# A change to a kernel

A Trainium2 kernel in raw Bass. Each change is traced through the code before it is run; then its result is given, and at the end why.

## The inputs

The reference program's inputs, by name, type and shape:

~~~text
x: float32 [16, 100, 512]
ctx_2048: float32 [16, 361, 512]
mask_BxS2_ik0: int32 [16, 361]
L0_xattn_ln1_w: float32 [512]
L0_xattn_ln1_b: float32 [512]
L0_xattn_ln2_w: float32 [512]
L0_xattn_ln2_b: float32 [512]
L0_xattn_maa_x: float32 [512]
L0_xattn_maa_w: float32 [512]
L0_xattn_maa_k: float32 [512]
L0_xattn_maa_v: float32 [512]
L0_xattn_maa_r: float32 [512]
L0_xattn_maa_g: float32 [512]
L0_xattn_maa_w1: float32 [512, 160]
L0_xattn_maa_w2: float32 [5, 32, 512]
L0_xattn_time_decay: float32 [512]
L0_xattn_decay_w1: float32 [512, 64]
L0_xattn_decay_w2: float32 [64, 512]
L0_xattn_faaaa: float32 [32, 16, 1]
L0_xattn_Wr: float32 [512, 512]
L0_xattn_Wk: float32 [512, 512]
L0_xattn_Wv: float32 [512, 512]
L0_xattn_Wg: float32 [512, 512]
L0_xattn_Wo: float32 [512, 512]
L0_xattn_gn_w: float32 [512]
L0_xattn_gn_b: float32 [512]
L0_xattn_fmaa_k: float32 [512]
L0_xattn_fmaa_r: float32 [512]
L0_xattn_fWk: float32 [512, 512]
L0_xattn_fWr: float32 [512, 512]
L0_xattn_fWv: float32 [512, 512]
L1_xattn_q_w: float32 [512, 512]
L1_xattn_q_b: float32 [512]
L1_xattn_kv_w: float32 [512, 1024]
L1_xattn_kv_b: float32 [1024]
L1_xattn_out_w: float32 [512, 512]
L1_xattn_out_b: float32 [512]
L1_xattn_postnorm_w: float32 [512]
L1_xattn_mlp_w1: float32 [512, 2048]
L1_xattn_mlp_b1: float32 [2048]
L1_xattn_mlp_w2: float32 [2048, 512]
L1_xattn_mlp_b2: float32 [512]
~~~

## The kernel

This version passes the check below. Parts that the changes do not touch are left out, as marked.

~~~python
from contextlib import ExitStack
import numpy as np
import concourse.bass as bass
from concourse import mybir
F32 = mybir.dt.float32
F32R = mybir.dt.float32r
I32 = mybir.dt.int32
ALU = mybir.AluOpType
ACT = mybir.ActivationFunctionType
P = 128
SEQS, LEN, C = 16, 100, 512
CTX = 361
CT = C // P
# ... lines 14 to 16 left out
TOK = SEQS * LEN
# ... lines 18 to 21 left out
AH, AD = 16, 32
KEYS = CTX + LEN
KT_N = 4
KT_W = 116
KPAD = KT_N * KT_W
FF = 4 * C
FT = FF // P
# ... lines 29 to 38 left out
PAIR = 2 * AH
T_LAG, HI_LAG, LO_LAG, PV_LAG = 2, 3, 3, 4
DRAIN = 7
W_CHUNKS = 4
# ... lines 43 to 49 stand in the diff
class Signal:
    def __init__(self, nc, ctx, name, per=1):
        self.sem, self.per = ctx.enter_context(nc.semaphore(name)), per
    def at(self, turn, k=None):
        k = self.per if k is None else k
        return turn * self.per + k
# ... lines 56 to 58 left out
    def at(self, word):
        self.word = word
# ... lines 61 to 72 left out
class Results:
# ... lines 74 to 78 left out
    def bank(self, key):
# ... lines 80 to 96 left out
def rwkv_perceiver(nc, xT, ctxT, mask, edgeT, s0T, vecs, w_mix1, w_mix2, w_dec1, w_dec2, w_kvrg,
                   w_off, w_q, w_kv, w_out, w_mlp1, w_mlp2, heads, heads_sum, heads_back, out):
    with ExitStack() as ctx:
        mem = Memory(nc)
        sb = mem.lay
        vec = sb("vec", [P, NVEC])
# ... lines 103 to 105 left out
        pick = heads_sb[:, 2 * P:6 * P].rearrange("p (i n) -> p i n", i=4)
# ... lines 107 to 111 left out
        one = sb("one", [P, 1])
# ... lines 113 to 116 left out
        def tile_ct(name, words=GT, dt=F32):
            return sb(name, [P, CT, words], dt)
# ... lines 119 to 160 left out
        pick_r = sb("pick_r", [P, 4, P], F32R)
        mem.at(phase_at)
        w_o = sb("w_o", [P, CT, C])
        b_at = mem.word
        mask_i = [sb(f"mask_i{p}", [P, CTX], I32) for p in range(2)]
        row_max, row_inv = (sb(n, [P, AH]) for n in ("row_max", "row_inv"))
        row_sum = [sb(f"row_sum{p}", [P, AH]) for p in range(2)]
        assert mem.word <= half_1_at
        mem.at(half_1_at)
        w_k, w_v = (mem.split(n, [P, CT, C]) for n in ("w_kk", "w_vv"))
# ... lines 171 to 180 stand in the diff
        o_tok = sb("o_tok", [P, C])
        o_T = tile_ct("o_T", LEN)
        mem.at(b_at)
        w_1 = [mem.split(f"w_1{c}", [P, CT, C]) for c in range(W_CHUNKS)]
        w_2 = [mem.split(f"w_2{c}", [P, FT // W_CHUNKS, C]) for c in range(W_CHUNKS)]
        attn = tile_ct("attn")
        square_c = attn
        res_in, res_out, mid = (tile_ct(n) for n in ("res_in", "res_out", "mid"))
# ... lines 189 to 195 left out
        q_mid = nc.dram_tensor("q_mid", [CT, P, TOK], F32, kind="Internal").ap()
        o_mid = nc.dram_tensor("o_mid", [CT, P, TOK], F32, kind="Internal").ap()
        ps_all = ctx.enter_context(nc.psum_tensor("ps_all", [P, 8, 512], F32))
        bank = [ps_all[:, i, :] for i in range(8)]
        ps_v = ps_all[:, 0:4, 0:GT]
        def vcol(name, ct):
            i = VECS.index(name) * CT + ct
# ... lines 203 to 208 stand in the diff
            return dram[:, :, bass.ds(g * GT, GT)].rearrange("c p n -> p c n")
        def sig(name, per=1):
            return Signal(nc, ctx, name, per)
# ... lines 212 to 218 stand in the diff
            eng.wait_ge(weights_in[n].sem, weights_due[phase, n])
        kvrg_hi, kvrg_lo = sig("kvrg_hi", 4), sig("kvrg_lo", 4)
# ... lines 221 to 242 left out
        readers |= {("mix", j, ct): (mix_scaled, n * CT + ct + 1) for n, j in enumerate(MIX_ORDER) for ct in range(CT)}
        readers |= {("k", ct): (k_ready, ct + 1) for ct in range(CT)} | {("v", ct): (v_ready, ct + 1) for ct in range(CT)}
# ... lines 245 to 251 stand in the diff
        start_state = sig("start_state", UNITS)
        outer_ready = sig("outer_ready", UNITS)
# ... lines 254 to 294 left out
        r1 = Results(nc, ctx, "r1_", bank[0:3], readers)
        readers = {(n, ct): (done, ct + 1) for n, done in (("fr", rr_ready), ("fk", relu_ready), ("fv", ff_ready), ("q", q_ready))
                   for ct in range(CT)}
# ... lines 298 to 312 stand in the diff
        t_full = sig("t_full", 2 * AH)
        pT_hi_set = sig("pT_hi_set", 2 * AH)
        pT_ready = sig("pT_ready", 2 * AH)
        pv_done = sig("pv_done", 2 * AH)
# ... lines 317 to 343 left out
        def runs(x, first):
            return x < PAIR and (x >= 0 or not first)
        block = ctx.enter_context(nc.Block())
        def rows(w):
            return w.rearrange("(c p) n -> p c n", p=P)
# ... lines 349 to 355 left out
        def _(sp):
# ... lines 357 to 398 left out
            def load_x3(g):
                sp.wait_ge(ext3_ready.sem, ext3_ready.at(g, 0))
                sp.dma_start(x_in3, group_cols(xT, g)).then_inc(x3_in.sem, 16)
                sp.dma_start(edge3, edgeT[bass.ds(g, 1), :, 0].rearrange("o p c b -> (o p) c b")).then_inc(x3_in.sem, 16)
# ... lines 403 to 405 left out
            def store_q(g):
                sp.wait_ge(q_ready.sem, q_ready.at(g))
                sp.dma_start(group_cols(q_mid, g), q_out).then_inc(q_stored.sem, 16)
            def load_h(b):
                sp.dma_start(h_raw[:, :, 0:CTX], ctxT[bass.ds(b, 1)].rearrange("o c p n -> (o p) c n")).then_inc(h_in.sem, 16)
                sp.dma_start(h_raw[:, :, CTX:KEYS], x_mid[:, :, bass.ds(b * LEN, LEN)].rearrange("c p n -> p c n")).then_inc(h_in.sem, 16)
# ... lines 412 to 423 left out
            sp.dma_start(w_k[2], rows(w_kv[0])).then_inc(weights_in[0].sem, 16)
            sp.dma_start(w_v[2], rows(w_kv[1])).then_inc(weights_in[1].sem, 16)
            sp.wait_ge(x3_stored.sem, 16 * (GROUPS - 1))
            load_h(0)
            store_x3(GROUPS - 1)
            store_q(GROUPS - 1)
# ... lines 430 to 442 stand in the diff
            def pair_io(i, first, last):
                for p in range(2):
                    if not last:
                        sp.wait_ge(h_lo_set.sem, h_lo_set.at(i, p + 2))
                        load_h(i * 2 + p + 2)
                    if p == 1 or not first:
# ... lines 449 to 454 stand in the diff
                pair_io(i, False, False)
            pair_io(PAIRS - 1, False, True)
            store_o(SEQS - 1, PAIRS, 0)
            sp.wait_ge(o_stored.sem, 16 * SEQS)
            sp.dma_start(attn, group_cols(o_mid, 0)).then_inc(attn_in.sem, 16)
            sp.dma_start(res_in, group_cols(x_mid, 0)).then_inc(attn_in.sem, 16)
            for c in range(W_CHUNKS):
                sp.dma_start(w_1[c][2], rows(w_mlp1)[:, :, c * C:(c + 1) * C]).then_inc(weights_in[2 * c].sem, 16)
                sp.dma_start(w_2[c][2], rows(w_mlp2)[:, c * CT:(c + 1) * CT, :]).then_inc(weights_in[2 * c + 1].sem, 16)
# ... lines 464 to 478 left out
        def _(pe):
            mm = nc.tensor.matmul
            pe.wait_ge(consts_set.sem, consts_set.per)
            def exact(ps, weights, moving, first, last):
                mm(ps, weights[0], moving[0], start=first, stop=False)
                mm(ps, weights[1], moving[0], start=False, stop=False)
                return mm(ps, weights[0], moving[1], start=False, stop=last)
            def project(res, g, key, w, ct, src):
                ps = res.claim(pe, g, key)
                cols = slice(ct * P, (ct + 1) * P)
# ... lines 489 to 501 left out
            def projections(g, first, last_group):
# ... lines 503 to 511 left out
                for j in MIX_ORDER:
                    rows_j = slice(MIXR * (j % 4), MIXR * (j % 4) + MIXR)
                    w, t = (mix2a_s, mix_t4_s) if j < 4 else (mix2b_s, mix_t1_s)
                    for ct in range(CT):
                        ps = ra.claim(pe, g, ("mix", j, ct))
                        cols = slice(ct * P, (ct + 1) * P)
# ... lines 518 to 543 left out
            projections(0, True, False)
            with pe.Fori(1, GROUPS - 1) as g:
                projections(g, False, False)
# ... lines 547 to 553 stand in the diff
                    if q == 0:
                        pe.wait_ge(v_lo_set.sem, v_lo_set.at(g, ct + 1))
                    if u > 0 or not first:
                        pe.wait_ge(outer_ready.sem, outer_ready.at(g, u))
                    for i in range(4):
                        rows_i = slice(32 * i, 32 * i + 32)
                        mm(ps_v[:, i, :], pick_r[rows_i, q, :], v_hi2[ct % 2][rows_i, :], start=True, stop=False)
                        last = mm(ps_v[:, i, :], pick_r[rows_i, q, :], v_lo2[ct % 2][rows_i, :], start=False, stop=True)
                    last.then_inc(vals_full.sem, 1)
                    if q == 1:
# ... lines 564 to 566 left out
                        mm(bank[6 + ct % 2][:, 0:GT], block_ones, rk2[:, ct % 2, :], start=True, stop=True).then_inc(bonus_full.sem, 1)
# ... lines 568 to 658 left out
                channel_mixing(g, g + 1)
            channel_mixing(GROUPS - 1, None)
            pe.wait_ge(q_ready.sem, CT * GROUPS)
# ... lines 662 to 680 stand in the diff
                make_kv(0, 0, n, (0, 1, 2, 3))
# ... lines 682 to 695 stand in the diff
                if runs(x, first):
                    pe.wait_ge(p_ready.sem, p_ready.at(i, x + 1))
                    if x >= 2 or not first:
                        pe.wait_ge(pT_ready.sem, pT_ready.at(i, x - 1))
                    for k in range(KT_N):
                        done = nc.tensor.transpose(bank[2 + x % 2][0:KT_W, k * LEN:(k + 1) * LEN], probs[x % 4][0:LEN, k * KT_W:(k + 1) * KT_W], ident[0:LEN, 0:LEN])
                    done.then_inc(t_full.sem, 1)
                x = t - PV_LAG
                if runs(x, first):
# ... lines 705 to 711 stand in the diff
                        pe.wait_ge(oT_ready.sem, oT_ready.at(i, b))
                    ps = bank[5 - h_x // (AH // 2)][0:LEN, h_x % (AH // 2) * 2 * AD:(h_x % (AH // 2) + 1) * 2 * AD]
                    for k in range(KT_N):
                        mm(ps, pT_hi[x % 4][0:KT_W, k, :], v_all[b % 2][0:KT_W, k, h_x].rearrange("p s d -> p (s d)"), start=k == 0, stop=False)
                        done = mm(ps[:, 0:AD], pT_lo[x % 4][0:KT_W, k, :], v_all[b % 2][0:KT_W, k, h_x, 0, :], start=False, stop=k == KT_N - 1)
                    done.then_inc(pv_done.sem, 1)
                if h == 5 and runs((p - 1) * AH, first):
                    pe.wait_ge(o_ready.sem, o_ready.at(i, p))
                    for ct in range(CT):
                        done = nc.tensor.transpose(bank[4][:, ct * LEN:(ct + 1) * LEN], o_tok[0:LEN, ct * P:(ct + 1) * P], ident[0:LEN, 0:LEN])
                    done.then_inc(oT_full.sem, 1)
            for t in range(PAIR):
                attend(0, t, True, False)
            with pe.Fori(1, PAIRS - 1) as i:
                for t in range(PAIR):
# ... lines 727 to 733 stand in the diff
                for ct in range(CT):
                    ps = rf.claim(pe, g, ("o", ct))
                    for kt in range(CT):
                        last = mm(ps[:, 0:GT], w_o[:, kt, ct * P:(ct + 1) * P], attn[:, kt, :], start=kt == 0, stop=kt == CT - 1)
# ... lines 738 to 744 left out
            def mlp(g, first, last_group):
                pe.wait_ge(mid_lo_set.sem, mid_lo_set.at(g))
                for f in range(FT + 2):
                    if f < FT:
                        c, cols = f // CT, slice(f % CT * P, (f % CT + 1) * P)
# ... lines 750 to 756 left out
                    if f >= 2:
# ... lines 758 to 761 left out
                        for ct in range(CT):
                            if e == 0:
                                pe.wait_ge(out_ready.sem, out_ready.at(g, 0))
                            cols = slice(ct * P, (ct + 1) * P)
# ... lines 766 to 779 left out
        def _(act):
# ... lines 781 to 790 left out
            def affine_1(g):
# ... lines 792 to 794 left out
                for ct in range(CT):
                    af(ext[:, ct, :, 1:LEN + 1], by_seq(xa[:, ct, :]), ACT.Identity,
                       bias=vcol("ln1_b", ct), scale=vcol("ln1_w", ct)).then_inc(ext_ready.sem, 1)
# ... lines 798 to 801 left out
            def projections(g, first, last_group):
# ... lines 803 to 806 left out
                for n, t in enumerate((mix_t4_s, mix_t1_s)):
                    act.wait_ge(mix_rank.sem, mix_rank.at(g, n + 1))
                    af(t[0], t[2], ACT.Copy).then_inc(mix_t_hi.sem, 1)
                for n in range(MIX - 1):
                    if first:
                        await_weights(act, "kvrg", n)
                        af(w_kvrg_s[n][0], w_kvrg_s[n][2], ACT.Copy).then_inc(kvrg_hi.sem, 1)
                    act.wait_ge(mixed_ready.sem, mixed_ready.at(g, n + 1))
                    af(mixed_s[n][0], mixed_s[n][2], ACT.Copy).then_inc(mixed_hi.sem, 1)
# ... lines 816 to 827 left out
                for ct in range(CT):
                    ps = ra.take(act, g, ("dec2", ct))
                    af(mixed_w[:, ct, :], ps[:, 0:GT], ACT.Exp, bias=vcol("time_decay", ct)).then_inc(dec_exp.sem, 1)
# ... lines 831 to 839 left out
            for w in (mix2a_s, mix2b_s):
                af(w[0], w[2], ACT.Copy).then_inc(mix2_hi.sem, 1)
            projections(0, True, False)
            with act.Fori(1, GROUPS - 1) as g:
# ... lines 844 to 850 stand in the diff
                af(v_hi2[ct % 2], rec_in[ct][:, 1, :], ACT.Copy).then_inc(v_hi_set.sem, 1)
            def recurrence(g, u, first, last):
# ... lines 853 to 856 left out
                af(ring[u % RING].rearrange("p j (b l) -> p j b l", b=GB)[:, :, :, 0], s0_in[ct][:, q], ACT.Copy).then_inc(start_state.sem, 1)
# ... lines 858 to 867 left out
            for n in range(5):
                await_weights(act, "off", n)
                af(w_off_s[n][0], w_off_s[n][2], ACT.Copy).then_inc(off_hi.sem, 1)
# ... lines 871 to 874 left out
            def channel_mixing(g, n):
# ... lines 876 to 905 left out
                if g is not None:
                    act.wait_ge(x3_ready.sem, x3_ready.at(g))
                    af(kk_s[0], x3_raw, ACT.Copy).then_inc(x3_hi_set.sem, 1)
# ... lines 909 to 911 left out
                if g is not None:
                    act.wait_ge(q_stored.sem, 16 * g)
                    for ct in (0, 1):
                        ps = r2.take(act, g, ("q", ct))
                        af(q_out[:, ct, :], ps[:, 0:GT], ACT.Identity, bias=vcol("q_b", ct)).then_inc(q_ready.sem, 1)
                if n is not None:
                    ps = r1.take(act, n, "var2")
                    af(std, ps[:, 0:GT], ACT.Sqrt, bias=eps[:, 0:1]).then_inc(std3.sem, 1)
                if g is not None:
                    for ct in (2, 3):
                        ps = r2.take(act, g, ("q", ct))
                        af(q_out[:, ct, :], ps[:, 0:GT], ACT.Identity, bias=vcol("q_b", ct)).then_inc(q_ready.sem, 1)
                if n is not None:
                    act.wait_ge(xk_ready.sem, xk_ready.at(n, 0))
                    af(ext3[:, :, :, 0], edge3, ACT.Copy).then_inc(ext3_ready.sem, 1)
                    for ct in range(CT):
                        act.wait_ge(normed3.sem, normed3.at(n, ct + 1))
                        af(ext3[:, ct, :, 1:LEN + 1], by_seq(x_in3[:, ct, :]), ACT.Identity,
                           bias=vcol("ln2_b", ct), scale=vcol("ln2_w", ct)).then_inc(ext3_ready.sem, 1)
                    for m, (x_s, ready) in enumerate(((xr_s, xr_ready), (xk_s, xk_ready))):
                        for ct in range(CT):
                            act.wait_ge(ready.sem, ready.at(n, ct + 1))
                            af(x_s[0][:, ct, :], x_s[2][:, ct, :], ACT.Copy).then_inc(xrk_hi.sem, 1)
# ... lines 935 to 938 left out
            def split_h(i, p, used):
                act.wait_ge(h_in.sem, 64 * i + 32 * p + 32)
# ... lines 941 to 956 stand in the diff
                if runs(x, first):
                    act.wait_ge(t_full.sem, t_full.at(i, x + 1))
                    if x >= 4 or not first:
                        act.wait_ge(pv_done.sem, pv_done.at(i, x - 3))
                    af(pT_hi[x % 4][0:KT_W, :, :], bank[2 + x % 2][0:KT_W, 0:KT_N * LEN].rearrange("p (k n) -> p k n", k=KT_N), ACT.Copy).then_inc(pT_hi_set.sem, 1)
                x = t - 1
                if runs(x, first):
                    b, h_x = divmod(x, AH)
# ... lines 965 to 974 stand in the diff
                    split_q(i + p, 1 - p, s_full.at(i, p * AH))
                if h == 6 and runs((p - 1) * AH, first):
# ... lines 977 to 979 left out
                    for ct in range(CT):
                        done = af(o_T[:, ct, :], bank[4][:, ct * LEN:(ct + 1) * LEN], ACT.Identity, bias=vcol("v_b", ct))
                    done.then_inc(oT_ready.sem, 1)
# ... lines 983 to 990 stand in the diff
            with act.Fori(1, PAIRS - 1) as i:
                for t in range(PAIR):
                    attend(i, t, False, False)
            for t in range(PAIR + DRAIN):
                attend(PAIRS - 1, t, False, True)
            act.wait_ge(o_stored.sem, 16 * SEQS)
# ... lines 997 to 999 left out
            def root_c(g):
                ps = rf.take(act, g, "ms")
                af(std, ps[:, 0:GT], ACT.Sqrt, bias=eps[:, 1:2]).then_inc(cstd_ready.sem, 1)
            def high_w(n):
                c = n // 2
                w = w_1[c] if n % 2 == 0 else w_2[c]
                await_weights(act, "mlp", n)
                af(w[0], w[2], ACT.Copy).then_inc(mlp_w_hi.sem, 1)
            def high_mid(g):
                act.wait_ge(mid_ready.sem, mid_ready.at(g))
                act.wait_ge(hid_full.sem, hid_full.at(g, 0))
                af(mid_hi, mid, ACT.Copy).then_inc(mid_hi_set.sem, 1)
            def mlp(g, first, last_group):
                for f in range(FT):
# ... lines 1014 to 1018 left out
                    af(hid[f % 4], bank[4 + f % 2][:, 0:GT], ACT.Gelu_apprx_tanh, bias=bias1(f)).then_inc(hid_ready.sem, 1)
# ... lines 1020 to 1033 left out
        def _(pool):
            tt = nc.gpsimd.tensor_tensor
            with pool.Fori(0, GROUPS) as g:
                for n in range(MIX):
                    pool.wait_ge(mix_scaled.sem, mix_scaled.at(g, (n + 1) * CT))
                    m = (mixed_s[n][2] if n < MIX - 1 else mixed_w).rearrange("p c (b l) -> p c b l", b=GB)
                    tt(m, m, ext[:, :, :, 1:LEN + 1], ALU.add).then_inc(mixed_ready.sem, 1)
            def low_v(g, ct):
                pool.wait_ge(v_hi_set.sem, v_hi_set.at(g, ct + 1))
                tt(v_lo2[ct % 2], rec_in[ct][:, 1, :], v_hi2[ct % 2].bitcast(F32), ALU.subtract).then_inc(v_lo_set.sem, 1)
            def recurrence(g, last):
                for u in range(UNITS):
# ... lines 1046 to 1051 left out
                    tt(ring[u % RING], ring[u % RING], spread(rec_in[ct][:, 2, :], 1, 4), ALU.mult).then_inc(weighed.sem, 1)
            low_v(0, 0)
            with pool.Fori(0, GROUPS - 1) as g:
                recurrence(g, False)
            recurrence(GROUPS - 1, True)
            with pool.Fori(0, GROUPS) as g:
# ... lines 1058 to 1081 stand in the diff
                    pool.wait_ge(hid_used.sem, hid_used.at(g, max(f - 3, 0)))
                    tt(hid_hi[f % 4], hid[f % 4], one.broadcast_to([P, GT]), ALU.mult).then_inc(hid_hi_set.sem, 1)
        @block.vector
        def _(dve):
# ... lines 1086 to 1091 left out
            def token_shift(dst, src, done):
                v.tensor_tensor(dst.rearrange("p c (b l) -> p c b l", b=GB), src[:, :, :, 0:LEN], src[:, :, :, 1:LEN + 1], ALU.subtract).then_inc(done.sem, 1)
            def mix_in(dst, moved, src, w, done):
                for ct in range(CT):
                    v.scalar_tensor_tensor(by_seq(dst[:, ct, :]), by_seq(moved[:, ct, :]), vcol(w, ct), src[:, ct, :, 1:LEN + 1],
                                           ALU.mult, ALU.add).then_inc(done.sem, 1)
            def centre_1(g):
                dve.wait_ge(mean_full.sem, mean_full.at(g))
                v.tensor_tensor(xa, xa, spread(bank[7][:, 0:GT], 1, CT), ALU.subtract).then_inc(centred_ready.sem, 1)
# ... lines 1101 to 1109 left out
            def low_mixed(g, n):
                dve.wait_ge(mixed_hi.sem, mixed_hi.at(g, n + 1))
                v.tensor_tensor(mixed_s[n][1], mixed_s[n][2], mixed_s[n][0].bitcast(F32), ALU.subtract).then_inc(mixed_lo.sem, 1)
            def projections(g, first, last_group):
                for n, t in enumerate((mix_t4_s, mix_t1_s)):
                    dve.wait_ge(mix_t_hi.sem, mix_t_hi.at(g, n + 1))
                    v.tensor_tensor(t[1], t[2], t[0].bitcast(F32), ALU.subtract).then_inc(mix_t_lo.sem, 1)
# ... lines 1117 to 1189 left out
            def channel_mixing(g, n):
# ... lines 1191 to 1231 left out
                if n is not None:
# ... lines 1233 to 1238 left out
                    v.tensor_tensor(x_in3, x2, spread(ps[:, 0:GT], 1, CT), ALU.subtract).then_inc(centred3.sem, 1)
# ... lines 1240 to 1247 left out
                    def mix3(x_s, ct, w, done):
                        v.scalar_tensor_tensor(by_seq(x_s[2][:, ct, :]), by_seq(shift3[:, ct, :]), vcol(w, ct), ext3[:, ct, :, 1:LEN + 1],
                                               ALU.mult, ALU.add).then_inc(done.sem, 1)
                    def low3(x_s, m, ct):
                        dve.wait_ge(xrk_hi.sem, xrk_hi.at(n, m * CT + ct + 1))
                        v.tensor_tensor(x_s[1][:, ct, :], x_s[2][:, ct, :], x_s[0][:, ct, :].bitcast(F32), ALU.subtract).then_inc(xrk_lo.sem, 1)
                    for ct in range(CT):
                        dve.wait_ge(ext3_ready.sem, ext3_ready.at(n, ct + 2))
                        v.tensor_tensor(by_seq(shift3[:, ct, :]), ext3[:, ct, :, 0:LEN], ext3[:, ct, :, 1:LEN + 1], ALU.subtract).then_inc(shift3_ready.sem, 1)
# ... lines 1257 to 1270 left out
            v.memset(h_raw[:, :, KEYS:KPAD], 0.0).then_inc(pads_set.sem, 1)
            for p in range(2):
                v.memset(mask_f[p][:, CTX:KPAD], 0.0).then_inc(pads_set.sem, 1)
# ... lines 1274 to 1292 stand in the diff
                if t < PAIR:
                    dve.wait_ge(s_full.sem, s_full.at(i, t + 1))
# ... lines 1295 to 1299 left out
                    v.tensor_tensor_reduce(out=probs[t % 4][0:LEN, 0:KEYS], in0=bank[t % 2][0:LEN, 0:KEYS], in1=mask_f[p][0:LEN, 0:KEYS],
                                           scale=-1.0 / AD, scalar=3.0e38, op0=ALU.add, op1=ALU.min,
                                           accum_out=row_max[0:LEN, h:h + 1]).then_inc(s_masked.sem, 1)
                if h == 12 and t < PAIR:
                    if p > 0 or not first:
                        dve.wait_ge(oT_full.sem, oT_full.at(i, p))
                    dve.wait_ge(pv_done.sem, pv_done.at(i, t - PV_LAG))
                    sum_heads(0, i, p * 2 + 1)
                if h == 4 and runs((p - 1) * AH, first):
                    dve.wait_ge(pv_done.sem, pv_done.at(i, p * AH))
# ... lines 1310 to 1312 left out
                    heads_o = o_tok[0:LEN, :].rearrange("p (h d) -> p h d", h=AH)
                    v.tensor_tensor(heads_o, heads_o, spread(row_inv[0:LEN, :], 2, AD), ALU.mult).then_inc(o_ready.sem, 1)
                x = t - LO_LAG
                if runs(x, first):
# ... lines 1317 to 1326 stand in the diff
                    dve.wait_ge(p_ready.sem, p_ready.at(i, p * AH))
                    v.reciprocal(row_inv[0:LEN, :], row_sum[(p - 1) % 2][0:LEN, :]).then_inc(inv_ready.sem, 1)
            def sum_heads(half, i, k):
                parts = bank[5 - half][0:LEN, :].rearrange("p (h s d) -> p h s d", h=AH // 2, s=2)
                dst = o_tok[0:LEN, half * C // 2:(half + 1) * C // 2].rearrange("p (h d) -> p h d", h=AH // 2)
                v.tensor_copy(dst, parts[:, :, 0, :]).then_inc(o_copied.sem, 1)
                dve.wait_ge(o_copied.sem, o_copied.at(i, k))
                v.tensor_tensor(dst, dst, parts[:, :, 1, :], ALU.add).then_inc(o_summed.sem, 1)
# ... lines 1335 to 1342 left out
            dve.wait_ge(o_stored.sem, 16 * SEQS)
            def residual(g):
                dve.wait_ge(attn_in.sem, 32 * g + 32)
                for ct in range(CT):
                    ps = rf.take(dve, g, ("o", ct))
                    v.scalar_tensor_tensor(mid[:, ct, :], ps[:, 0:GT], vcol("out_b", ct), res_in[:, ct, :], ALU.add, ALU.add).then_inc(resid_ready.sem, 1)
            def norm_c(g):
# ... lines 1350 to 1352 left out
                for ct in range(CT):
                    v.scalar_tensor_tensor(mid[:, ct, :], mid[:, ct, :], vcol("postnorm_w", ct), rstd, ALU.mult, ALU.mult).then_inc(mid_ready.sem, 1)
            def low_mid(g):
                dve.wait_ge(mid_hi_set.sem, mid_hi_set.at(g))
                v.tensor_tensor(mid_lo, mid, mid_hi.bitcast(F32), ALU.subtract).then_inc(mid_lo_set.sem, 1)
            def mlp(g, first, last_group):
# ... lines 1359 to 1383 left out
def head_constants():
    row = np.arange(P)
    head, chan = row % HPT, row // HPT
    same = (head[:, None] == head[None, :]).astype(np.float32)
    pick = (same[:, None, :] * (chan[:, None, None] % 4 == np.arange(4)[None, :, None])).astype(np.float32)
# ... lines 1389 to 1392 left out
    for ct in range(CT):
# ... lines 1394 to 1396 left out
def kernel(**inputs):
# ... lines 1398 to 1401 left out
    l1 = {k[len("L1_xattn_"):]: v for k, v in a.items() if k.startswith("L1_")}
    def channels(x):
        return x.transpose(2, 0, 1).reshape(CT, P, -1)
    def tiles(x):
        return x.reshape(-1, P).T
    ctx = a["ctx_2048"]
    kv_w = l1["kv_w"].reshape(C, C, 2)
    kv_b = l1["kv_b"].reshape(C, 2)
    def by_row(x, axis):
        x = np.moveaxis(x, axis, 0)
        x = x.reshape(CT, HPT, RS, -1).transpose(0, 2, 1, 3).reshape(x.shape)
        return np.moveaxis(x, 0, axis)
    named = {**l0, **l1, "k_b": kv_b[:, 0], "v_b": kv_b[:, 1], "faaaa": l0["faaaa"].reshape(C)}
# ... lines 1415 to 1417 left out
    s0 = ctx[:, 2:2 + RS].reshape(GROUPS, GB, CT, HPT, RS, 4, 4).transpose(0, 4, 3, 2, 6, 5, 1).reshape(GROUPS, P, CT, QUADS, 4, GB)
    edge = ctx[:, 0:2].reshape(GROUPS, GB, 2, CT, P).transpose(0, 4, 2, 3, 1)
# ... lines 1420 to 1426 stand in the diff
        "w_off": np.stack([by_row(l0["Wo"].T, 0)] + [l0[n].T for n in ("fWr", "fWk", "fWv")]),
        "w_q": l1["q_w"], "w_kv": kv_w.transpose(2, 0, 1), "w_out": l1["out_w"],
        "w_mlp1": l1["mlp_w1"], "w_mlp2": l1["mlp_w2"],
        "heads": heads, "heads_sum": heads_sum, "heads_back": heads_back,
    }
    arrays = {k: np.ascontiguousarray(v) for k, v in arrays.items()}
# ... lines 1433 to 1439 left out
~~~

## The check

Each version is built for the chip and then run in the instruction-level simulator with its race detector on. The run must end, and the outputs must be finite and agree with the reference within bounds. A version can fail by a data race, a semaphore race, a deadlock, NaN or inf, wrong values, a read of memory that it has not written, or a refusal by the build. The simulator fills memory that was never written with NaN and refuses most reads of bytes that still belong to an earlier tile.

## Change 1, to the kernel above

~~~diff
--- before.py
+++ after.py
@@ -43,7 +43,7 @@
 VECS = ["ln1_w", "ln1_b", "ln2_w", "ln2_b", "maa_x", "maa_w", "maa_k", "maa_v", "maa_r", "maa_g",
         "time_decay", "faaaa", "gn_w", "gn_b", "fmaa_k", "fmaa_r", "q_b", "k_b", "v_b", "out_b",
         "postnorm_w", "mlp_b2"]
-NVEC = len(VECS) * CT + FT
+NVEC = len(VECS) * CT + FT + AH
 def spread(ap, axis, n):
     a = ap.unsqueeze(axis)
     return a.broadcast_to(list(a.shape[:axis]) + [n] + list(a.shape[axis + 1:]))
@@ -171,10 +171,11 @@
         h_raw = tile_ct("h_raw", KPAD)
         assert mem.word <= half_2_at
         mem.at(half_2_at)
-        h_hi, h_lo, kT_hi, kT_lo = ([tile_ct(f"{n}{p}", KPAD, F32R) for p in range(2)] for n in ("h_hi", "h_lo", "kT_hi", "kT_lo"))
+        h_hi, h_lo = ([tile_ct(f"{n}{p}", KPAD, F32R) for p in range(2)] for n in ("h_hi", "h_lo"))
+        k_stack = sb("k_stack", [3 * AD, AH, KPAD], F32R)
         v_all = [sb(f"v_all{p}", [P, KT_N, AH, 2, AD], F32R) for p in range(2)]
-        q_raw = [tile_ct(f"q_raw{p}", LEN) for p in range(2)]
-        q_hi, q_lo = ([tile_ct(f"{n}{p}", LEN, F32R) for p in range(2)] for n in ("q_hi", "q_lo"))
+        q_raw = sb("q_raw", [3 * AD, AH, LEN])
+        q_stack = [sb(f"q_stack{p}", [3 * AD, AH, LEN], F32R) for p in range(2)]
         mask_f = [sb(f"mask_f{p}", [P, KPAD]) for p in range(2)]
         probs = [sb(f"probs{t}", [P, KPAD]) for t in range(4)]
         pT_hi, pT_lo = ([sb(f"{n}{t}", [P, KT_N, LEN], F32R) for t in range(4)] for n in ("pT_hi", "pT_lo"))
@@ -203,6 +204,8 @@
             return vec[:, i:i + 1]
         def bias1(m):
             return vec[:, len(VECS) * CT + m:len(VECS) * CT + m + 1]
+        def k_bias(h):
+            return vec[0:AD, NVEC - AH + h:NVEC - AH + h + 1]
         def by_seq(ap):
             return ap.rearrange("p (b l) -> p b l", b=GB)
         def group_cols(dram, g):
@@ -212,7 +215,7 @@
         loaded = sig("loaded")
         weights_in = [sig(f"weights_in{n}") for n in range(2 * W_CHUNKS)]
         weights_due = {}
-        for phase, number in (("kvrg", 4), ("off", 5), ("kv", 2), ("mlp", 2 * W_CHUNKS)):
+        for phase, number in (("kvrg", 4), ("off", 5), ("kv", 3), ("mlp", 2 * W_CHUNKS)):
             for n in range(number):
                 weights_due[phase, n] = 16 + sum(16 for other, m in weights_due if m == n)
         def await_weights(eng, phase, n):
@@ -245,7 +248,6 @@
         readers |= {"dec1": (dec_rank, 1)} | {("r", ct): (r_ready, ct + 1) for ct in range(CT)}
         readers |= {("dec2", ct): (dec_exp, ct + 1) for ct in range(CT)} | {("g", ct): (g_ready, ct + 1) for ct in range(CT)}
         ra = Results(nc, ctx, "ra", bank[0:5], readers)
-        pick_set = sig("pick_set")
         tile_in = [sig(f"tile_in{ct}") for ct in range(CT)]
         v_hi_set, v_lo_set = sig("v_hi_set", CT), sig("v_lo_set", CT)
         vals_full = sig("vals_full", UNITS)
@@ -298,15 +300,14 @@
         r2 = Results(nc, ctx, "r2_", bank[3:7], readers)
         kv_w_hi = sig("kv_w_hi", 2)
         kv_w_lo = sig("kv_w_lo", 2)
-        o_w_in = sig("o_w_in")
         pads_set = sig("pads_set", 7)
         h_in = sig("h_in")
         q_in = [sig(f"q_in{p}") for p in range(2)]
         h_hi_set, h_lo_set, q_hi_set, q_lo_set = (sig(n, 2) for n in ("h_hi_set", "h_lo_set", "q_hi_set", "q_lo_set"))
         mask_ready = sig("mask_ready", 2)
         kv_full = sig("kv_full", 16)
-        kv_hi_set = sig("kv_hi_set", 16)
-        kv_done = sig("kv_done", 16)
+        v_hi_ready, v_done = sig("v_hi_ready", 2 * KT_N), sig("v_done", 2 * KT_N)
+        k_hi_ready, k_done = sig("k_hi_ready", 2 * AH), sig("k_done", 2 * AH)
         s_full = sig("s_full", 2 * AH)
         s_masked = sig("s_masked", 2 * AH)
         p_ready = sig("p_ready", 2 * AH)
@@ -430,13 +431,16 @@
             sp.wait_ge(x3_stored.sem, 16 * GROUPS)
             sp.wait_ge(q_stored.sem, 16 * GROUPS)
             def load_q(b, p):
-                sp.dma_start(q_raw[p], q_mid[:, :, bass.ds(b * LEN, LEN)].rearrange("c p n -> p c n")).then_inc(q_in[p].sem, 16)
+                by_head = q_mid.rearrange("c p n -> (c p) n").rearrange("(h r) n -> r h n", r=AD)
+                for m in range(3):
+                    sp.dma_start(q_raw[m * AD:(m + 1) * AD], by_head[:, :, bass.ds(b * LEN, LEN)]).then_inc(q_in[p].sem, 16)
                 sp.dma_start(mask_i[p][0:LEN, :], mask[bass.ds(b, 1), :].broadcast_to([LEN, CTX])).then_inc(q_in[p].sem, 16)
             load_q(0, 0)
+            sp.wait_ge(q_lo_set.sem, 1)
             load_q(1, 1)
             sp.wait_ge(h_lo_set.sem, 1)
             load_h(1)
-            sp.dma_start(w_o, rows(w_out)).then_inc(o_w_in.sem, 16)
+            sp.dma_start(w_o, rows(w_out)).then_inc(weights_in[2].sem, 16)
             def store_o(b, turn, k):
                 sp.wait_ge(oT_ready.sem, oT_ready.at(turn, k))
                 sp.dma_start(o_mid[:, :, bass.ds(b * LEN, LEN)].rearrange("c p n -> p c n"), o_T).then_inc(o_stored.sem, 16)
@@ -449,6 +453,7 @@
                         store_o(i * 2 + p - 1, i, p)
                     if not last:
                         sp.wait_ge(s_full.sem, s_full.at(i, (p + 1) * AH))
+                        sp.wait_ge(q_lo_set.sem, q_lo_set.at(i, p + 2))
                         load_q(i * 2 + p + 2, p)
             pair_io(0, True, False)
             with sp.Fori(1, PAIRS - 1) as i:
@@ -547,7 +552,6 @@
             projections(GROUPS - 1, False, True)
             pe.wait_ge(w_ready.sem, w_ready.at(GROUPS - 1))
             pe.wait_ge(g_ready.sem, g_ready.at(GROUPS - 1))
-            pe.wait_ge(pick_set.sem, 1)
             def recurrence(g, u, first):
                 if u < UNITS:
                     ct, q = divmod(u, QUADS)
@@ -662,19 +666,23 @@
             pe.wait_ge(kv_w_lo.sem, kv_w_lo.per)
             pe.wait_ge(pads_set.sem, pads_set.per)
             def make_kv(i, p, n, kts):
+                m = n // 2
                 if kts[0] == 0:
-                    pe.wait_ge(kv_done.sem, kv_done.at(i, max(p * 8 + n - 1, 0)))
+                    if n % 2 == 1:
+                        pe.wait_ge(v_done.sem, v_done.at(i, p * KT_N + m))
+                    else:
+                        pe.wait_ge(k_done.sem, k_done.at(i, p * AH + 4 * m))
                     if n == 0:
                         pe.wait_ge(h_lo_set.sem, h_lo_set.at(i, p + 1))
                 ps = bank[6 + n % 2]
                 for kt in kts:
                     h = (h_hi[p][:, kt, :], h_lo[p][:, kt, :])
-                    if n < CT:
-                        cols = slice(n * P, (n + 1) * P)
+                    if n % 2 == 1:
+                        cols = slice(m * KT_W, (m + 1) * KT_W)
+                        last = exact(ps[0:KT_W, :], (h[0][:, cols], h[1][:, cols]), (w_v[0][:, kt, :], w_v[1][:, kt, :]), kt == 0, kt == CT - 1)
+                    else:
+                        cols = slice(m * P, (m + 1) * P)
                         last = exact(ps[:, 0:KPAD], (w_k[0][:, kt, cols], w_k[1][:, kt, cols]), h, kt == 0, kt == CT - 1)
-                    else:
-                        cols = slice((n - CT) * KT_W, (n - CT + 1) * KT_W)
-                        last = exact(ps[0:KT_W, :], (h[0][:, cols], h[1][:, cols]), (w_v[0][:, kt, :], w_v[1][:, kt, :]), kt == 0, kt == CT - 1)
                 if kts[-1] == CT - 1:
                     last.then_inc(kv_full.sem, 1)
             for n in range(8):
@@ -682,14 +690,12 @@
             def attend(i, t, first, last):
                 p, h = divmod(t, AH)
                 if t < PAIR:
+                    pe.wait_ge(k_done.sem, k_done.at(i, t + 1))
                     if h == 0:
-                        pe.wait_ge(kv_done.sem, kv_done.at(i, p * 8 + CT))
                         pe.wait_ge(q_lo_set.sem, q_lo_set.at(i, p + 1))
-                    ct, rows_h = h // 4, slice(AD * (h % 4), AD * (h % 4) + AD)
                     if t >= 2 or not first:
                         pe.wait_ge(s_masked.sem, s_masked.at(i, t - 1))
-                    exact(bank[t % 2][0:LEN, 0:KPAD], (q_hi[p][rows_h, ct, :], q_lo[p][rows_h, ct, :]),
-                          (kT_hi[p][rows_h, ct, :], kT_lo[p][rows_h, ct, :]), True, True).then_inc(s_full.sem, 1)
+                    mm(bank[t % 2][0:LEN, 0:KPAD], q_stack[p][:, h, :], k_stack[:, h, :], start=True, stop=True).then_inc(s_full.sem, 1)
                     if p == 0 or not last:
                         make_kv(i + p, 1 - p, h // 2, (0, 1) if h % 2 == 0 else (2, 3))
                 x = t - T_LAG
@@ -705,7 +711,7 @@
                     b, h_x = divmod(x, AH)
                     pe.wait_ge(pT_ready.sem, pT_ready.at(i, x + 1))
                     if h_x == 0:
-                        pe.wait_ge(kv_done.sem, kv_done.at(i, (b + 1) * 8))
+                        pe.wait_ge(v_done.sem, v_done.at(i, (b + 1) * KT_N))
                         if b > 0 or not first:
                             pe.wait_ge(o_summed.sem, o_summed.at(i, 2 * b - 1))
                     if h_x == AH // 2 and (b > 0 or not first):
@@ -727,7 +733,7 @@
                     attend(i, t, False, False)
             for t in range(PAIR + DRAIN):
                 attend(PAIRS - 1, t, False, True)
-            pe.wait_ge(o_w_in.sem, 16)
+            await_weights(pe, "kv", 2)
             pe.wait_ge(oT_ready.sem, SEQS)
             def project_out(g):
                 pe.wait_ge(attn_in.sem, 32 * g + 32)
@@ -844,7 +850,7 @@
                 projections(g, False, False)
             projections(GROUPS - 1, False, True)
             act.wait_ge(g_ready.sem, g_ready.at(GROUPS - 1))
-            af(pick_r, pick, ACT.Copy).then_inc(pick_set.sem, 1)
+            af(pick_r, pick, ACT.Copy)
             def high_v(g, ct, used):
                 act.wait_ge(tile_in[ct].sem, 32 * g + 32)
                 act.wait_ge(vals_full.sem, used)
@@ -941,16 +947,23 @@
                 act.wait_ge(kv_full.sem, used)
                 af(h_hi[p], h_raw, ACT.Copy).then_inc(h_hi_set.sem, 1)
             def split_q(i, p, used):
-                act.wait_ge(q_in[p].sem, 32 * i + 32)
+                act.wait_ge(q_in[p].sem, 64 * i + 64)
                 act.wait_ge(s_full.sem, used)
-                af(q_hi[p], q_raw[p], ACT.Copy).then_inc(q_hi_set.sem, 1)
-            def high_kv(i, p, n):
-                act.wait_ge(kv_full.sem, kv_full.at(i, p * 8 + n + 1))
-                ps = bank[6 + n % 2]
-                if n < CT:
-                    af(kT_hi[p][:, n, :], ps[:, 0:KPAD], ACT.Identity, bias=vcol("k_b", n)).then_inc(kv_hi_set.sem, 1)
-                else:
-                    af(v_all[p][0:KT_W, n - CT, :, 0, :], ps[0:KT_W, :].rearrange("p (h d) -> p h d", h=AH), ACT.Copy).then_inc(kv_hi_set.sem, 1)
+                af(q_stack[p], q_raw, ACT.Copy).then_inc(q_hi_set.sem, 1)
+            def high_values(i, p, c, used):
+                act.wait_ge(kv_full.sem, kv_full.at(i, p * 8 + 2 * c + 2))
+                act.wait_ge(pv_done.sem, used)
+                af(v_all[p][0:KT_W, c, :, 0, :], bank[7][0:KT_W, :].rearrange("p (h d) -> p h d", h=AH), ACT.Copy).then_inc(v_hi_ready.sem, 1)
+            def high_keys(i, p, ct, heads_k, used):
+                act.wait_ge(kv_full.sem, kv_full.at(i, p * 8 + 2 * ct + 1))
+                act.wait_ge(s_full.sem, used)
+                for a in heads_k:
+                    h, rows_a = 4 * ct + a, slice(AD * a, AD * a + AD)
+                    bias = vcol("k_b", ct)[rows_a]
+                    done = af(k_stack[0:AD, h, :], bank[6][rows_a, 0:KPAD], ACT.Identity, bias=bias)
+                    if a % 2 == 0:
+                        done = af(k_stack[AD:2 * AD, h, :], bank[6][rows_a, 0:KPAD], ACT.Identity, bias=bias)
+                    done.then_inc(k_hi_ready.sem, 1)
             def attend(i, t, first, last):
                 p, h = divmod(t, AH)
                 x = t - HI_LAG
@@ -965,10 +978,14 @@
                     act.wait_ge(s_masked.sem, s_masked.at(i, x + 1))
                     af(probs[x % 4][0:LEN, 0:KEYS], probs[x % 4][0:LEN, 0:KEYS], ACT.Exp, bias=row_max[0:LEN, h_x:h_x + 1], scale=-1.0,
                        accum_out=row_sum[b % 2][0:LEN, h_x:h_x + 1]).then_inc(p_ready.sem, 1)
-                if h == 0 and t < PAIR and runs(t - AH, first):
-                    high_kv(i, p, 7)
-                elif h % 2 == 0 and h > 0 and t < PAIR and (p == 0 or not last):
-                    high_kv(i + p, 1 - p, h // 2 - 1)
+                if h == 0 and t < PAIR and (p > 0 or not first):
+                    high_values(i, p, 3, 0)
+                elif t < PAIR and (p == 0 or not last):
+                    if h % 4 >= 2:
+                        c, pair = h // 4, (2 * (h % 4) - 4, 2 * (h % 4) - 3)
+                        high_keys(i + p, 1 - p, c, pair, s_full.at(i, p * AH + 4 * c + pair[1] + 1))
+                    elif h % 4 == 0 and h > 0:
+                        high_values(i + p, 1 - p, h // 4 - 1, pv_done.at(i, p * AH))
                 if h == 9 and not last:
                     split_h(i + 1, p, kv_full.at(i, p * 8 + 8))
                 if h == 7 and t < PAIR and (p == 0 or not last):
@@ -983,8 +1000,9 @@
             act.wait_ge(pads_set.sem, pads_set.per)
             split_h(0, 0, 0)
             split_q(0, 0, 0)
-            for n in range(8):
-                high_kv(0, 0, n)
+            for c in range(CT):
+                high_keys(0, 0, c, (0, 1, 2, 3), 0)
+                high_values(0, 0, c, 0)
             split_h(0, 1, 0)
             for t in range(PAIR):
                 attend(0, t, True, False)
@@ -1058,24 +1076,27 @@
                 for ct in range(CT):
                     pool.wait_ge(relu_ready.sem, relu_ready.at(g, ct + 1))
                     tt(kk_s[2][:, ct, :], kk_s[2][:, ct, :], kk_s[2][:, ct, :], ALU.mult).then_inc(kk_ready.sem, 1)
-            def split_h(i, p):
+            def split_h(i, p, before):
                 pool.wait_ge(h_hi_set.sem, h_hi_set.at(i, p + 1))
+                pool.wait_ge(q_lo_set.sem, before)
                 tt(h_lo[p], h_raw, h_hi[p].bitcast(F32), ALU.subtract).then_inc(h_lo_set.sem, 1)
-            def split_q(i, p):
+            def split_q(i, p, before):
                 pool.wait_ge(q_hi_set.sem, q_hi_set.at(i, p + 1))
-                tt(q_lo[p], q_raw[p], q_hi[p].bitcast(F32), ALU.subtract).then_inc(q_lo_set.sem, 1)
+                pool.wait_ge(h_lo_set.sem, before)
+                tt(q_stack[p][AD:2 * AD], q_raw[AD:2 * AD], q_stack[p][AD:2 * AD].bitcast(F32), ALU.subtract).then_inc(q_lo_set.sem, 1)
             def attend(i, p, last_seq, last_pair):
                 if not last_pair:
-                    split_h(i + 1, p)
+                    split_h(i + 1, p, q_lo_set.at(i, p + 1))
                 if not last_seq:
-                    split_q(i + p, 1 - p)
-            split_h(0, 0)
-            split_q(0, 0)
-            split_h(0, 1)
+                    split_q(i + p, 1 - p, SEQS if last_pair else h_lo_set.at(i, p + 3))
+            split_h(0, 0, 0)
+            split_q(0, 0, 1)
+            split_h(0, 1, 1)
             with pool.Fori(0, PAIRS - 1) as i:
                 attend(i, 0, False, False)
                 attend(i, 1, False, False)
             attend(PAIRS - 1, 0, False, True)
+            pool.wait_ge(q_lo_set.sem, SEQS)
             with pool.Fori(0, GROUPS) as g:
                 for f in range(FT):
                     pool.wait_ge(hid_ready.sem, hid_ready.at(g, f + 1))
@@ -1274,19 +1295,23 @@
             for t in range(4):
                 v.memset(probs[t][:, KEYS:KPAD], 0.0).then_inc(pads_set.sem, 1)
             dve.wait_ge(pads_set.sem, pads_set.per)
-            def low_kv(i, p, n):
-                dve.wait_ge(kv_hi_set.sem, kv_hi_set.at(i, p * 8 + n + 1))
-                ps = bank[6 + n % 2]
-                if n < CT:
-                    v.scalar_tensor_tensor(kT_lo[p][:, n, :], ps[:, 0:KPAD], vcol("k_b", n), kT_hi[p][:, n, :].bitcast(F32),
-                                           ALU.add, ALU.subtract).then_inc(kv_done.sem, 1)
-                else:
-                    v.tensor_tensor(v_all[p][0:KT_W, n - CT, :, 1, :], ps[0:KT_W, :].rearrange("p (h d) -> p h d", h=AH),
-                                    v_all[p][0:KT_W, n - CT, :, 0, :].bitcast(F32), ALU.subtract).then_inc(kv_done.sem, 1)
-            for n in range(8):
-                low_kv(0, 0, n)
+            def low_values(i, p, c):
+                dve.wait_ge(v_hi_ready.sem, v_hi_ready.at(i, p * KT_N + c + 1))
+                v.tensor_tensor(v_all[p][0:KT_W, c, :, 1, :], bank[7][0:KT_W, :].rearrange("p (h d) -> p h d", h=AH),
+                                v_all[p][0:KT_W, c, :, 0, :].bitcast(F32), ALU.subtract).then_inc(v_done.sem, 1)
+            def low_keys(i, p, ct, heads_k):
+                for a in heads_k:
+                    h, rows_a = 4 * ct + a, slice(AD * a, AD * a + AD)
+                    dve.wait_ge(k_hi_ready.sem, k_hi_ready.at(i, p * AH + h + 1))
+                    if a % 2 == 1:
+                        v.tensor_copy(k_stack[AD:2 * AD, h, :], k_stack[0:AD, h, :].bitcast(F32))
+                    v.scalar_tensor_tensor(k_stack[2 * AD:3 * AD, h, :], bank[6][rows_a, 0:KPAD], k_bias(h), k_stack[0:AD, h, :].bitcast(F32),
+                                           ALU.add, ALU.subtract).then_inc(k_done.sem, 1)
+            for c in range(CT):
+                low_keys(0, 0, c, (0, 1, 2, 3))
+                low_values(0, 0, c)
             def mask_scores(i, p):
-                dve.wait_ge(q_in[p].sem, 32 * i + 32)
+                dve.wait_ge(q_in[p].sem, 64 * i + 64)
                 v.tensor_scalar(mask_f[p][0:LEN, 0:CTX], mask_i[p][0:LEN, :], 0.0, MASKED, ALU.is_equal, ALU.mult).then_inc(mask_ready.sem, 1)
             def attend(i, t, first, last):
                 p, h = divmod(t, AH)
@@ -1317,10 +1342,13 @@
                     dve.wait_ge(pT_hi_set.sem, pT_hi_set.at(i, x + 1))
                     v.tensor_tensor(pT_lo[x % 4][0:KT_W, :, :], bank[2 + x % 2][0:KT_W, 0:KT_N * LEN].rearrange("p (k n) -> p k n", k=KT_N),
                                     pT_hi[x % 4][0:KT_W, :, :].bitcast(F32), ALU.subtract).then_inc(pT_ready.sem, 1)
-                if h == 0 and t < PAIR and runs(t - AH, first):
-                    low_kv(i, p, 7)
-                elif h % 2 == 0 and h > 0 and t < PAIR and (p == 0 or not last):
-                    low_kv(i + p, 1 - p, h // 2 - 1)
+                if h == 0 and t < PAIR and (p > 0 or not first):
+                    low_values(i, p, 3)
+                elif t < PAIR and (p == 0 or not last):
+                    if h % 4 >= 2:
+                        low_keys(i + p, 1 - p, h // 4, (2 * (h % 4) - 4, 2 * (h % 4) - 3))
+                    elif h % 4 == 0 and h > 0:
+                        low_values(i + p, 1 - p, h // 4 - 1)
                 if h == 12 and t < PAIR and (p == 0 or not last):
                     mask_scores(i + p, 1 - p)
                 if h == 2 and runs((p - 1) * AH, first):
@@ -1420,7 +1448,7 @@
     arrays = {
         "xT": channels(a["x"]), "ctxT": ctx.transpose(0, 2, 1).reshape(SEQS, CT, P, CTX), "mask": a["mask_BxS2_ik0"],
         "edgeT": edge, "s0T": s0,
-        "vecs": np.concatenate([tiles(named[n]) for n in VECS] + [tiles(l1["mlp_b1"])], 1),
+        "vecs": np.concatenate([tiles(named[n]) for n in VECS] + [tiles(l1["mlp_b1"]), np.tile(kv_b[:, 0].reshape(AH, AD).T, (P // AD, 1))], 1),
         "w_mix1": l0["maa_w1"], "w_mix2": l0["maa_w2"].reshape(MIX * MIXR, C),
         "w_dec1": l0["decay_w1"], "w_dec2": by_row(l0["decay_w2"], 1),
         "w_kvrg": np.stack([by_row(l0[n].T, 1) for n in ("Wk", "Wv", "Wr", "Wg")]),
~~~

### Trace

**1. Hunks in order.**
- NVEC grows by AH = 16 columns, and `vecs` gets `kv_b` tiled by head.
- `kT_*`, `q_hi` and `q_lo` give way to one `k_stack` [96,16,464], one `q_raw` [96,16,100] and two `q_stack`.
- `k_bias(h)` is added. Phase "kv" now has 3 weights.
- `pick_set` and `o_w_in` are removed. `kv_hi_set`/`kv_done` become `v_hi_ready`/`v_done` (8) and `k_hi_ready`/`k_done` (32).
- `load_q` issues four DMAs, with `q_lo_set` waits before reuse. `w_o` increments `weights_in[2]`.
- `make_kv` alternates keys (bank 6) and values (bank 7). Scores become one K=96 matmul.
- PV waits on `v_done`. PE takes `w_o` by `await_weights(pe, "kv", 2)`.
- ACT, Pool and DVE splits follow the new layout.

**2. Space.** `k_stack` is 16·464·4 = 29696 bytes, equal to the four old kT tiles. `q_raw` is 6400, as before. The two `q_stack` take 12800 against 6400. Growth is 6400 bytes, plus 64 in `vec`. `half_1_at`, `half_2_at` and `Memory` are left out, so no total can be formed, and neither can the overlap of the shifted pads with the earlier phase.

**3. Bias columns.** VECS takes 88 columns and b1 16 (88..103). `k_bias(h)` reads 104+h, rows 0..31, filled by `reshape(AH, AD).T`. `vcol("k_b", ct)[rows_a]` holds channel 128ct+32a+d, the same head 4ct+a. They agree.

**4. Algebra of the stack.** ACT writes q_hi to all three blocks of `q_stack`, and Pool replaces rows 32..63 by q−q_hi. `k_stack` rows are k_hi, k_hi, k−k_hi. The sum is hi·hi + lo·hi + hi·lo, the old `exact`. `by_head` maps channel 32h+r to [r,h], matching the keys.

**5. Legality.** The DVE `scalar_tensor_tensor` has in0 in PSUM, in1 `k_stack[0:AD]` and scalar `vec[0:AD]`, both SBUF at partition 0. The quadrant rule for SBUF inputs is met. Pool reads `q_raw[AD:2*AD]` and `q_stack[p][AD:2*AD]`, both at 32, with no PSUM. ACT reads its bias at the input's partitions. All operands are legal.

**6. Is `pick_r` still ordered before PE reads it?** The ACT copy has no increment now. ACT is strict FIFO, and `high_v` follows it with `v_hi_set`. Pool waits on that before `v_lo_set`, and PE at q=0 waits `v_lo_set.at(g, ct + 1)` before the first `pick_r` matmul. That wait closes it.

**7. `q_raw`, now single.** First trip: `load_q(0,0)`, wait `q_lo_set` ≥ 1, `load_q(1,1)`. The first split is finished by ACT and Pool then. Middle trip i=3, p=1: the wait is 2·3+3 = 9, meaning sequences 0..8 are split, before loading 9. Each load adds 64 to `q_in[p]`, and readers wait 64i+64. Overwriting `q_stack[1-p]` waits `s_full` 32i+16p, all scores of the sequence that last used it.

**8. Pool waits.** In `attend(0,0)`, `split_h` waits q_lo ≥ 1 and `split_q` waits h_lo ≥ 3, which the preceding `split_h(1,0)` gives. In `attend(6,1)`, h_lo ≥ 16 is given by `split_h(7,1)`. The final `q_lo_set` count is 1+14+1 = 16 = SEQS. No cycle: ACT's split at h=7 needs only a load already issued.

**9. `k_stack`, single across sequences.** At h=4c+2 ACT handles heads 4c and 4c+1, waiting `s_full` through 4c+1. At h=4c+3 it handles the next two, waiting through 4c+3. PE makes n=2c at h=4c and 4c+1, so `kv_full` is there. DVE waits `k_hi_ready` per head, so its writes inherit the `s_full` order. PE head 16 needs `k_done` 17, which DVE gives at t=2. At t=16, `make_kv` n=0 needs 32, given by DVE at t=15, whose needs PE met by t=15. No deadlock appears.

**10. Bank 6.** DVE reads quadrant a while ACT may read quadrant a+1. The Trainium skill (PSUM) says different quadrants of one bank do not collide. ACT returns to quadrant a only after PE waited `k_done` 16s+4m. Same-quadrant accesses are ordered.

**11. Values.** Chunk 0 at h=4 waits `pv_done` 16(2i+p), finished by PE at h=3. Chunk 3 comes at h=0 of the next sequence and follows on ACT's queue. PE's n=1 at h=2 waits `v_done` 4s, given at h=0. PV at h=4 waits all four chunks. The preambles run keys then values for c=0..3 on every engine, and in its second half the last trip skips the next sequence's creation everywhere alike.

**12. `w_o` on `weights_in[2]`.** Due counts for n=2 are kvrg 16, off 32, kv 48, mlp 64. SP issues `sp.dma_start(w_o, rows(w_out)).then_inc(weights_in[2].sem, 16)` early. Much later, for c=1, it issues `sp.dma_start(w_1[c][2], ...).then_inc(weights_in[2 * c].sem, 16)`, also index 2. The numbers add up, but does anything make the first complete before the second is issued?

SP's waits between them are on `h_lo_set`, `s_full`, `q_lo_set`, `oT_ready` and `o_stored`. None depends on `w_o`, whose only printed consumer is `project_out`. The only printed wait for 48 is PE's `await_weights(pe, "kv", 2)` after its last `attend`, and SP does not wait for PE to pass it. So both DMAs may formally be in flight on one semaphore. From 32, eight increments of `w_o` and eight of `w_1[1]` reach 48, and PE would read an incomplete `w_o`. The DMA page of the Trainium skill warns of exactly this, two DMAs in flight sharing one semaphore, and says completion is not FIFO per issuing engine.

**13. Do the other shared counts have this hole?** `weights_in[0]` and `[1]` carry `w_k` and `w_v`, which ACT awaits before the kv splits. Everything up to `o_stored` follows from those, so their mlp loads are ordered. Indices 3 and up have no kv entry. The removed `o_w_in` was the private semaphore that kept index 2 clean.

**14. Weighing.** Layout, counts, slot reuse and queue cycles close on named waits. What remains is the wait for 48 that either the `w_o` or the `w_1[1]` increments can meet, unordered on every schedule in the happens-before sense, although timing would usually hide it. Values should come out right in simulated time, so the semaphore check is forecast to report first. The residual doubts are whether the detector tracks DMA increments this strictly, and the unseen addresses.

Verdict before the run: it fails with a semaphore race (chance of passing: 27 in 100).

### Result

The version passed the check.

## Why change 1 passed

A near version failed with a data race:

~~~text
RaceCondition: Serialization hazard (Pool instruction with Q7 core 2 reading SBUF partitions 32-47 then Pool instruction with Q7 core 0 reading SBUF partitions 32-47): the earlier instruction is Pool instruction #125 and engine Pool is only synchronized with Pool instructions through #124 when the current instruction issues; two Q7 cores both reading, or both writing, the same 16 SBUF partitions at the same time can corrupt data and hang the Pool engine (seen on trn2 hardware). Make the Pool engine wait for the earlier instruction's completion before it issues the current one.
Earlier instruction:
[cut]
~~~

From that version to this one (the hunks that bear on the fault; 8 others are left out):

~~~diff
--- before.py
+++ after.py
@@ -1076,22 +1077,25 @@
                     pool.wait_ge(relu_ready.sem, relu_ready.at(g, ct + 1))
                     tt(kk_s[2][:, ct, :], kk_s[2][:, ct, :], kk_s[2][:, ct, :], ALU.mult).then_inc(kk_ready.sem, 1)
-            def split_h(i, p):
+            def split_h(i, p, before):
                 pool.wait_ge(h_hi_set.sem, h_hi_set.at(i, p + 1))
+                pool.wait_ge(q_lo_set.sem, before)
                 tt(h_lo[p], h_raw, h_hi[p].bitcast(F32), ALU.subtract).then_inc(h_lo_set.sem, 1)
-            def split_q(i, p):
+            def split_q(i, p, before):
                 pool.wait_ge(q_hi_set.sem, q_hi_set.at(i, p + 1))
+                pool.wait_ge(h_lo_set.sem, before)
                 tt(q_stack[p][AD:2 * AD], q_raw[AD:2 * AD], q_stack[p][AD:2 * AD].bitcast(F32), ALU.subtract).then_inc(q_lo_set.sem, 1)
             def attend(i, p, last_seq, last_pair):
                 if not last_pair:
-                    split_h(i + 1, p)
+                    split_h(i + 1, p, q_lo_set.at(i, p + 1))
                 if not last_seq:
-                    split_q(i + p, 1 - p)
-            split_h(0, 0)
-            split_q(0, 0)
-            split_h(0, 1)
+                    split_q(i + p, 1 - p, SEQS if last_pair else h_lo_set.at(i, p + 3))
+            split_h(0, 0, 0)
+            split_q(0, 0, 1)
+            split_h(0, 1, 1)
             with pool.Fori(0, PAIRS - 1) as i:
                 attend(i, 0, False, False)
                 attend(i, 1, False, False)
             attend(PAIRS - 1, 0, False, True)
+            pool.wait_ge(q_lo_set.sem, SEQS)
             with pool.Fori(0, GROUPS) as g:
                 for f in range(FT):
~~~

The riskiest point is Pool's change of start partition. `tt(h_lo[p], h_raw, ...)` starts at partition 0, so core 2 reads partitions 32-47. `tt(q_stack[p][AD:2 * AD], q_raw[AD:2 * AD], ...)` starts at 32, so core 0 reads them. The message states the rule: two Q7 cores must not both read, or both write, the same 16 partitions at once.

The near version's `split_q` waited only on `q_hi_set`, ACT's signal. Its message, core 2 then core 0, likely names a `split_h` followed by a `split_q`.

Here `pool.wait_ge(h_lo_set.sem, before)` precedes each q split and `pool.wait_ge(q_lo_set.sem, before)` each later h split. The counts fit:
- the first calls use 0, 1, 1;
- in the loop, `split_h` waits for q_lo 2i+1, then 2i+2;
- `split_q` waits for h_lo 2i+3, then 2i+4;
- the last `split_q` waits for 16, all h splits.

`pool.wait_ge(q_lo_set.sem, SEQS)` guards the return to start 0 in the `hid_hi` loop. The old kernel's `q_lo[p]` and `h_lo[p]` both started at 0, which protected them.

On a chip. No chip run of this version is shown, and a pass in the simulator leaves that open.

The trace in hindsight. Step 12 is wrong. It quoted "completion is not FIFO per issuing engine" and stopped, though SP waits `o_stored.sem, 16 * SEQS` before issuing `w_1[1]`. The DMA page says each participating engine's increment is a strongly ordered write, landing after every earlier write from that engine, and that 128-partition shapes use 16 engines. `w_o` and the `store_o` DMAs after it both have 128 partitions outermost. The full `o_stored` count therefore puts the data and increments of `w_o` before `w_1[1]`. The page's warning concerns a later DMA on fewer engines, or two still in flight. How the checker orders them is not shown.

Step 14 ranked that supposed fault first; by this reasoning the passing version does not have it.

Steps 5 and 8 treated the Pool lines as a quadrant check and a deadlock count. Neither asked which Q7 core serves partitions 32-47 at starts 0 and 32, so the purpose of `before` went unseen.

Step 2 also miscounts. The two old `q_raw` tiles, [P, CT, LEN] each, took 2·4·100·4 = 3200 bytes per partition, so the new 6400 is not "as before", and the growth in that region is 9600 bytes, not 6400.

To carry over. When a change makes consecutive Pool instructions start at different partitions, map the Q7 cores from each start and look for a wait on the earlier one's completion. Before calling a shared DMA semaphore racy, check whether a full wait on a later DMA of the same queue over the same 16 engines already orders the two.
